# A change to a kernel

A Trainium2 kernel in raw Bass. Each change is traced through the code before it is run; then its result is given, and at the end why.

## The inputs

From the reference program:

~~~python
kernel_name = 'mk_seq_postln_d2_jaxref_r4_9a4b2d'
~~~

The reference program's inputs, by name, type and shape:

~~~text
L0_attn_x: float32 [2, 2048, 256]
L0_attn_rms1_w: float32 [256]
L0_attn_rms2_w: float32 [256]
L0_attn_in_proj_w: float32 [1024, 256]
L0_attn_conv_w: float32 [512, 4]
L0_attn_conv_b: float32 [512]
L0_attn_x_proj_w: float32 [48, 512]
L0_attn_dt_proj_w: float32 [512, 16]
L0_attn_dt_proj_b: float32 [512]
L0_attn_A_log: float32 [512, 16]
L0_attn_D_skip: float32 [512]
L0_attn_out_proj_w: float32 [256, 512]
L0_attn_fc1_w: float32 [512, 256]
L0_attn_fc1_b: float32 [512]
L0_attn_fc2_w: float32 [512, 512]
L0_attn_fc2_b: float32 [512]
L0_attn_fc3_w: float32 [256, 512]
L0_attn_fc3_b: float32 [256]
L0_ffn_Wr: float32 [256, 8]
L0_ffn_Wg: float32 [8, 256, 128]
L0_ffn_Wu: float32 [8, 256, 128]
L0_ffn_Wd: float32 [8, 128, 256]
L0_ffn_Sg: float32 [256, 256]
L0_ffn_Su: float32 [256, 256]
L0_ffn_Sd: float32 [256, 256]
L0_ffn_expert_bias: float32 [8]
L1_attn_Wq: float32 [256, 256]
L1_attn_Wk: float32 [256, 256]
L1_attn_Wv: float32 [256, 256]
L1_attn_Wo: float32 [256, 256]
L1_ffn_ln_g: float32 [256]
L1_ffn_ln_b: float32 [256]
L1_ffn_w_qkv_l: float32 [256, 1536]
L1_ffn_w_out_l: float32 [512, 256]
L1_ffn_null_q: float32 [256]
L1_ffn_rt_q: float32 [1, 256]
L1_ffn_rt_kv: float32 [1, 256]
L1_ffn_rms_g: float32 [256]
L1_ffn_w_q_h: float32 [256, 512]
L1_ffn_w_kv_h: float32 [256, 8, 128]
L1_ffn_null_kv: float32 [2, 8, 64]
L1_ffn_w_out_h: float32 [512, 256]
~~~

## The kernel

This version passes the check below. Parts that the changes do not touch are left out, as marked.

~~~python
import math
from contextlib import ExitStack
import concourse.bass as bass
from concourse import mybir
F32 = mybir.dt.float32
BF16 = mybir.dt.bfloat16
F32R = mybir.dt.float32r
I32 = mybir.dt.int32
U32 = mybir.dt.uint32
ALU = mybir.AluOpType
ACT = mybir.ActivationFunctionType
AXX = mybir.AxisListType.X
P = 128
D = 256
DH = D // P
BATCH, SEQ = 2, 2048
# ... lines 17 to 357 left out
        def since(eng, sem, count):
            if count > 0:
                eng.wait_ge(S[sem], count)
# ... lines 361 to 1135 left out
                    for mm in range(2):
                        drives(2 * (Q * i + q) + mm)
                    for mm in range(2):
                        if mm == 1 and Q * i + q + 1 < Q * GROUPS:
                            bs_came(Q * i + q + 1)
                        scans(2 * (Q * i + q) + mm)
                        if (q, mm) == (1, 1) and one:
                            gate(i - 1, 1)
                        if (q, mm) == (3, 1) and i == LAST:
                            statistic(i - 2, 0)
                        if (q, mm) == (5, 1) and two and i < LAST:
                            statistic(i - 2, 0)
                        if (q, mm) == (7, 0) and i == LAST:
                            statistic(i - 2, 1)
                        if (q, mm) == (10, 1) and two and i < LAST:
                            statistic(i - 2, 1)
                        if (q, mm) == (19, 1):
                            gate(i, 0)
                        if (q, mm) == (21, 1) and two and i < LAST:
                            statistic(i - 2, 2)
                        if (q, mm) == (23, 0) and i == LAST:
                            statistic(i - 2, 2)
                        if (q, mm) == (23, 1) and i == LAST:
                            statistic(i - 2, 3)
                        if (q, mm) == (23, 1) and two and i < LAST:
                            statistic(i - 2, 3)
                        if (q, mm) == (24, 0) and i == LAST:
                            variances(i - 2)
                        if (q, mm) == (26, 0) and two and i < LAST:
                            variances(i - 2)
                        if (q, mm) == (29, 0) and i == LAST:
                            statistic(i - 1, 0)
                        if (q, mm) == (30, 0) and i == LAST:
                            statistic(i - 1, 1)
                        if (q, mm) == (30, 0) and i == LAST:
                            statistic(i - 1, 2)
                        if (q, mm) == (31, 0) and i == LAST:
                            statistic(i - 1, 3)
                        if (q, mm) == (31, 1) and i == LAST:
                            variances(i - 1)
            def first_dt(m):
                dve.wait_ge(S["first_w"], m + 1)
                v.scalar_tensor_tensor(out=ex[:, m, :], in0=ln[:, m, :], scalar=neg_one[:, :], in1=ex[:, m, :], op0=ALU.add, op1=ALU.subtract)\
                 .then_inc(S["first_rest"] if m == 0 else S["rest_done"], 1)
                dve.wait_ge(S["first_log"], m + 1)
                dve.wait_ge(S["first_rest"] if m == 0 else S["rest_done"], 1)
                v.scalar_tensor_tensor(out=ln[:, m, :], in0=dt[:, m, :], scalar=ln_one[:, :], in1=ex[:, m, :], op0=ALU.add, op1=ALU.subtract)\
                 .then_inc(S["first_log_full"] if m == 0 else S["log_full"], 1)
                dve.wait_ge(S["dt_abs"], m + 1)
                dve.wait_ge(S["first_log_full"] if m == 0 else S["log_full"], 1)
                v.tensor_tensor(out=dt[:, m, :], in0=ramp[:, m, :], in1=ln[:, m, :], op=ALU.add).then_inc(S["first_dt"] if m == 0 else S["dt_done"], 1)
                dve.wait_ge(S["first_dt"] if m == 0 else S["dt_done"], 1)
                v.tensor_tensor(out=weight[m][:, :], in0=dt[:, m, :], in1=u[:, m, :], op=ALU.mult).then_inc(S["w_moved"], 1)
            dve.wait_ge(S["made"], MADE)
            dve.wait_ge(S["w_first"], FIRST)
            for m in range(MB):
                for k in range(CONV):
                    v.tensor_scalar(tap_of(m, k), K["ident"][:, :], conv_w[:, m, k:k + 1], None, ALU.mult).then_inc(S["taps_made"], 1)
            for m in range(MB):
                v.tensor_scalar(diag_skip[:, m, :], K["ident"][:, :], skip[:, m:m + 1], None, ALU.mult).then_inc(S["diags"], 1)
            for m in ON_DVE:
                for k in range(CONV - 1):
                    first_tap(m, k)
            dve.wait_ge(S["ln_one"], 1)
            first_dt(0)
            first_dt(1)
            bs_came(0)
            for i in range(GROUPS):
                body(i)
            gate(LAST, 1)
E = 8
FE = 128
FS = 256
UNITS = FS // P
SUNITS = GROUPS * UNITS
FRONT_GROUPS = 3
FRONT = UNITS * FRONT_GROUPS
NT = SEQ // P
NB = 2 * NT + E - 1
PAIRS_OF = -(-NB // 2)
ALL_PAIRS = BATCH * PAIRS_OF
LCH = 8
CHUNKS_OF = 2 * NT // LCH
XRING, ERING, CRING = 16, 3, 16
LATE_GROUPS = (GROUPS - 2, GROUPS - 1)
MOMENTS, NORMALS = {8: 3, 11: 4, 13: 5}, {11: 3, 14: 4, 15: 5}
# ... lines 1222 to 1227 stand in the diff
def back_extras(u):
    return {9: (("sx", 0, 0), ("sx", 0, 1)), 10: (("sq", 0, 0), ("sq", 0, 1)), 11: (("sk", 0, 0), ("sk", 0, 1)),
            SUNITS - 1: tuple(("sv", 0, a) for a in range(GT))}.get(u, ())
def blocks_of(q):
    return min(2, NB - 2 * (q % PAIRS_OF))
FIRST_UNITS = (("xT", 0, 0), ("xT", 0, 1), ("xT", 1, 0), ("xT", 1, 1))
OPENING_UNITS = FIRST_UNITS + (("lg", 0, 0), ("xT", 2, 0), ("xT", 2, 1), ("lg", 1, 0),
                               ("xT", 3, 0), ("xT", 3, 1), ("lg", 2, 0), ("lg", 3, 0))
def moe_turns():
    order = [(unit, k % 2) for k, unit in enumerate(OPENING_UNITS)]
    order += [(front_extras(u, at), 1) for u in range(FRONT) for at in range(3) if front_extras(u, at)]
    order += [((kind, b, 0), 0) for b in range(BATCH) for kind in ("cnt", "list")]
    order += [(unit, k % 2) for k, unit in enumerate(unit for u in range(FRONT, SUNITS) for unit in back_extras(u))]
    found = {}
    for bank in range(2):
        mine = [unit for unit, at in order if at == bank]
        for turn, unit in enumerate(mine):
            found[unit] = (bank, turn, mine[turn - 1] if turn else None)
    return found
def moe_emptied(kind, i, k):
    return {"xT": ("xT_full", DH * i + k + 1), "lg": ("logit_out", i + 1), "cnt": ("cnt_used", i + 1), "list": ("lists_full", i + 1),
            "sx": ("sx_full", k + 1), "sq": ("sq_low", k + 1), "sk": ("sk_low", k + 1), "sv": ("sv_full", k + 1)}[kind]
def moe_phase(nc, X, K, Wr, Wg, Wu, Wd, Sg, Su, Sd, expert_bias):
    K["experts"] = (Wr, Wg, Wu, Wd, Sg, Su, Sd, expert_bias)
def experts_block(nc, X, K, I, T):
    Wr, Wg, Wu, Wd, Sg, Su, Sd, expert_bias = K["experts"]
    with ExitStack() as ctx:
        A = Alloc(nc, ctx, "moe")
        flat = lambda a: a[:, :, :].rearrange("p m q -> p (m q)")
        halves = lambda a: a.rearrange("p (h t) -> p h t", h=DH)
        wr, ebias = A.sb("wr", [P, DH, E]), A.sb("ebias", [P, E])
        ws, sd = A.sb("ws", [P, UNITS, 2, DH, P]), A.sb("sd", [P, UNITS, D])
        table = T["V"][:, :, :, :].rearrange("p n h d -> p (n h d)")
        EW = E * 2 * FE
        gu_in = table[:, 0:DH * EW].rearrange("p (h e c f) -> p h e c f", h=DH, e=E, c=2)
        dn_in = table[:, DH * EW:DH * EW + E * D].rearrange("p (e d) -> p e d", e=E)
        later = K["wqkv"][:, :, :].rearrange("p h e -> p (h e)")
        silu, prod = ([later[:, (2 * n + k) * GN:(2 * n + k + 1) * GN] for k in range(2)] for n in range(2))
        xT = [T["qh"], T["ql"], T["kh"], A.sb("xT3", [P, DH, GN]), T["xT"], A.sb("xT5", [P, DH, GN]), A.sb("xT6", [P, DH, GN]), halves(later[:, 4 * GN:6 * GN])]
        xrow = [nc.dram_tensor(f"token_rows{b}", (SEQ, D), F32).ap() for b in range(BATCH)]
        erow = [nc.dram_tensor(f"expert_rows{b}", (NB * P, D), F32).ap() for b in range(BATCH)]
        wide = T["wide"]
        x_ring = [wide[:, k * 2 * D:(k + 1) * 2 * D].bitcast(F32).rearrange("p (b d) -> p b d", b=2) for k in range(XRING)]
        c_ring = [wide[:, (XRING + k) * 2 * D:(XRING + k + 1) * 2 * D].bitcast(F32).rearrange("p (s d) -> p s d", s=2) for k in range(CRING)]
        xbT = [flat(T["qh"])[:, k * GN:(k + 1) * GN].rearrange("p (b h r) -> p b h r", b=2, h=DH) for k in range(2)]
        sil, hid = ([flat(T["ql"])[:, (2 * n + k) * D:(2 * n + k + 1) * D].rearrange("p (b f) -> p b f", b=2) for k in range(2)] for n in range(2))
        hT = [flat(T["kl"])[:, k * D:(k + 1) * D].rearrange("p (b r) -> p b r", b=2) for k in range(2)]
        eo = [flat(T["kh"])[:, 0:GN], flat(T["kh"])[:, GN:2 * GN], flat(T["kl"])[:, GN:2 * GN]]
        hot_r = [flat(T[n]).bitcast(BF16).rearrange("p (j r) -> p j r", j=LCH) for n in ("wq", "wk")]
        vb = [flat(T[n]).bitcast(BF16)[:, 0:LCH * NB * 2].rearrange("p (j k c) -> p j k c", j=LCH, c=2) for n in ("wv", "wo")]
        hot_b = A.sb("hot_b", [P, LCH, NB], BF16)
        before, ones = A.sb("before", [P, P], BF16), A.sb("all", [P, P], BF16)
        rank, go_on = A.sb("rank", [P, NT, E]), A.sb("go_on", [P, E, NT])
        iota_r, iota_b, steps, one8 = A.sb("iota_r", [P, P]), A.sb("iota_b", [P, NB]), A.sb("steps", [P, NT]), A.sb("one8", [P, E])
        ptok, ttok = A.sb("ptok", [P, 1]), A.sb("ttok", [P, NT])
        lg, eq, key, first, second = (A.sb(n, [P, NT, E]) for n in ("lg", "eq", "key", "first", "second"))
        both, incl, pos, over_n = A.sb("both", [P, E, NT], BF16), A.sb("incl", [P, E, NT]), A.sb("pos", [P, E, NT]), A.sb("over_n", [P, E, NT])
        m1, m2, km, th = (A.sb(n, [P, NT]) for n in ("m1", "m2", "km", "th"))
        nb, upto, base = (A.sb(n, [P, E]) for n in ("nb", "upto", "base"))
        past, expert = A.sb("past", [1, NB, E]), A.sb("expert", [1, NB])
        posf, rf, bf = (A.sb(n, [P, 2, NT]) for n in ("posf", "rf", "bf"))
        ru, bu = (A.sb(n, [P, 2, NT], U32) for n in ("ru", "bu"))
        p1, p2 = ([A.sb(f"{n}_{b}", [P, NT]) for b in range(BATCH)] for n in ("p1", "p2"))
        posu = [A.sb(f"posu{b}", [P, 2, NT], U32) for b in range(BATCH)]
        listu = [A.sb(f"listu{b}", [P, NB], U32) for b in range(BATCH)]
        etab = [A.sb(f"etab{b}", [1, NB], U32) for b in range(BATCH)]
        stat = [A.sb(f"stat{k}", [P, GT, 6]) for k in range(2)]
        mv, rstd = ([A.sb(f"{n}{k}", shape) for k in range(2)] for n, shape in (("mv", [P, GT, 2]), ("rstd", [P, GT])))
        pg, pu, po = ([A.ps(f"{n}{k}") for k in range(2)] for n in ("pg", "pu", "po"))
        bank = [A.ps(f"bank{k}") for k in range(2)]
        ph = bank[1]
        S = {n: A.sem(n) for n in (
            "thin_in", "shared_in", "gu_in", "dn_in", "spill0", "spill1", "consts", "xT_full", "logit_out", "route", "gap", "tanh", "weights", "both_full",
            "cnt_used", "hot_full", "listed", "lists_full", "etab_full", "gated", "upped", "silued", "prod_done", "downed", "x_added",
            "xb_turned", "xb_copied", "gu_done", "sil_done", "h_done", "h_turned", "hT_full", "eo_done", "eo_copied",
            "mix", "combined", "late_var", "late_root", "late_done", "var_done", "rstd_done", "x_done", "made", "ones", "ones_in", "next_in",
            "sx_full", "sq_high", "sq_low", "sk_high", "sk_low", "sv_full")}
        placed = [A.sem(f"placed{s}") for s in range(2)]
        bank_full = [A.sem(f"bank{k}_full") for k in range(2)]
        xg_in = [A.sem(f"xg_in{k}") for k in range(XRING)]
        cg_in = [A.sem(f"cg_in{k}") for k in range(CRING)]
        eo_out = [A.sem(f"eo_out{k}") for k in range(ERING)]
        TURN = moe_turns()
        block = ctx.enter_context(nc.Block())
        CONSTS, MADE = 13, 2
        LAST_FRONT = ("lg", GROUPS - 1, 0)
        def since(eng, sem, count):
            if count > 0:
                eng.wait_ge(S[sem], count)
        def stored(eng, pairs):
            for k in range(ERING):
                if len(range(k, pairs, ERING)):
                    eng.wait_ge(eo_out[k], 16 * len(range(k, pairs, ERING)))
        @block.sync
        def _(sp):
            sp.dma_start(wr[:, :, :], Wr.rearrange("(h p) e -> p h e", p=P)).then_inc(S["thin_in"], 16)
            sp.dma_start(ebias[:, :], expert_bias.unsqueeze(0).to_broadcast([P, E])).then_inc(S["thin_in"], 16)
            for n in range(UNITS):
                for c, src in enumerate((Sg, Su)):
                    sp.dma_start(ws[:, n, c, :, :], src[n]).then_inc(S["shared_in"], 16)
            sp.dma_start(sd[:, :, :], Sd.rearrange("(n p) d -> p n d", p=P)).then_inc(S["shared_in"], 16)
            sp.dma_start(xrow[0].rearrange("(t p) d -> p t d", p=P), X[:, 0:NT, :]).then_inc(S["spill0"], 16)
            for h in range(DH):
                for c, src in enumerate((Wg, Wu)):
                    sp.dma_start(gu_in[:, h, :, c, :], src[:, h, :, :]).then_inc(S["gu_in"], 16)
            sp.dma_start(dn_in, Wd.rearrange("e f d -> f e d")).then_inc(S["dn_in"], 16)
            sp.wait_ge(S["late_done"], GT)
            sp.dma_start(xrow[1].rearrange("(t p) d -> p t d", p=P), X[:, NT:2 * NT, :]).then_inc(S["spill1"], 16)
            for q in range(ALL_PAIRS):
                b, k = divmod(q, PAIRS_OF)
                if q == PAIRS_OF:
                    sp.wait_ge(S["lists_full"], BATCH)
                    for n in "qkvo":
                        sp.dma_start(T["w" + n][:, :, :], I["L1_attn_W" + n].rearrange("(h p) e -> p h e", p=P)).then_inc(S["next_in"], 16)
                sp.wait_ge(S["eo_copied"], q + 1)
                n = blocks_of(q)
                sp.dma_start(erow[b][2 * k * P:(2 * k + n) * P, :].rearrange("(c p) d -> p c d", p=P),
                             eo[q % ERING][:, 0:n * D].rearrange("p (c d) -> p c d", c=n)).then_inc(eo_out[q % ERING], 16)
            sp.wait_ge(S["sq_low"], DH)
            for k, (at, src) in enumerate(((0, T["qh"]), (SD, T["qh"]), (2 * SD, T["ql"]))):
                for s in range(2):
                    if k:
                        sp.wait_ge(placed[s], 16 * k)
                    sp.dma_start(T["QP0"][64 * s + at:64 * s + at + SD, :, :].bitcast(F32), src[:, s, :]).then_inc(placed[s], 16)
            sp.wait_ge(S["sk_low"], DH)
            sp.wait_ge(S["ones"], 1)
            sp.wait_ge(S["xb_turned"], ALL_PAIRS)
            for s in range(2):
                for half in range(2):
                    at = 64 * s + SROWS - 1
                    sp.dma_start(T["KP"][at:at + 1, :, half * GN:(half + 1) * GN].bitcast(F32), table[0:SH // 2, 6 * GN:7 * GN])\
                      .then_inc(S["ones_in"], 16)
            for k, (at, src) in enumerate(((0, T["kh"]), (SD, T["kl"]), (2 * SD, T["kh"]))):
                for s in range(2):
                    sp.wait_ge(placed[s], 16 * (3 + k))
                    sp.dma_start(T["KP"][64 * s + at:64 * s + at + SD, :, 0:GN].bitcast(F32), src[:, s, :]).then_inc(placed[s], 16)
            sp.wait_ge(S["thin_in"], 32)
            sp.wait_ge(S["shared_in"], 80)
            sp.wait_ge(S["gu_in"], 64)
            sp.wait_ge(S["dn_in"], 16)
            sp.wait_ge(S["spill0"], 16)
            sp.wait_ge(S["spill1"], 16)
            sp.wait_ge(S["next_in"], 64)
            sp.wait_ge(S["ones_in"], 64)
            stored(sp, ALL_PAIRS)
            for s in range(2):
                sp.wait_ge(placed[s], 96)
        @block.gpsimd
        def _(pool):
            g = nc.gpsimd
            ready = Steps(pool, S["consts"])
            ready.then(g.iota(rank[:, :, :], pattern=[[0, NT], [-1, E]], base=E, channel_multiplier=0, allow_small_or_imprecise_dtypes=True))
            ready.then(g.memset(before[:, :], 1.0))
            ready.then(g.memset(ones[:, :], 1.0))
            ready.then(g.memset(one8[:, :], 1.0))
            ready.then(g.iota(iota_r[:, :], pattern=[[1, P]], base=0, channel_multiplier=0, allow_small_or_imprecise_dtypes=True))
            ready.then(g.iota(iota_b[:, :], pattern=[[1, NB]], base=0, channel_multiplier=0, allow_small_or_imprecise_dtypes=True))
            ready.then(g.iota(steps[:, :], pattern=[[P, NT]], base=0, channel_multiplier=0, allow_small_or_imprecise_dtypes=True))
            ready.then(g.iota(ttok[:, :], pattern=[[P, NT]], base=0, channel_multiplier=0, allow_small_or_imprecise_dtypes=True))
            ready.then(g.iota(ptok[:, :], pattern=[[0, 1]], base=0, channel_multiplier=1, allow_small_or_imprecise_dtypes=True))
            ready.then(g.memset(go_on[:, :, :], 1.0))
            ready.chain(g.memset(T["band"][:, :], 0.0))
            ready.then(g.memset(go_on[:, :, 0], 0.0))
            ready.chain(g.affine_select(out=before[:, :], in_=before[:, :], compare_op=ALU.is_gt, fill=0.0, base=0, pattern=[[1, P]],
                                        channel_multiplier=-1))
            ready.chain(g.affine_select(out=T["band"][:, :], in_=T["band"][:, :], compare_op=ALU.is_ge, fill=-BIG, base=-1,
                                        pattern=[[1, KEYS]], channel_multiplier=-1))
            ready.then(g.affine_select(out=T["band"][:, :], in_=T["band"][:, :], compare_op=ALU.is_ge, fill=-BIG, base=P,
                                       pattern=[[-1, KEYS]], channel_multiplier=1))
            pool.wait_ge(S["late_var"], 1)
            g.tensor_tensor(out=rstd[1][:, :], in0=mv[1][:, :, 1], in1=K["neghalf"][:, 0:GT], op=ALU.pow).then_inc(S["late_root"], 1)
            def fetch(q):
                b, k = divmod(q, PAIRS_OF)
# ... lines 1401 to 1407 stand in the diff
            def collect(m):
# ... lines 1409 to 1415 stand in the diff
            def root(j):
                pool.wait_ge(S["var_done"], j + 1)
                since(pool, "x_done", GT * (j - 1))
                g.tensor_tensor(out=rstd[j % 2][:, :], in0=mv[j % 2][:, :, 1], in1=K["neghalf"][:, 0:GT], op=ALU.pow).then_inc(S["rstd_done"], 1)
            ahead = ALL_PAIRS - 4
            for q in range(ahead):
                fetch(q)
            for m in range(TILES):
                collect(m)
                if m < ALL_PAIRS - ahead:
                    fetch(ahead + m)
                if m in ROOTS:
                    root(ROOTS.index(m))
        @block.tensor
        def _(pe):
            t = nc.tensor
            def take(*unit):
                b, turn_, before_ = TURN[unit]
                if before_:
                    name, count_ = moe_emptied(*before_)
                    pe.wait_ge(S[name], count_)
                return bank[b]
            def fill(ins, *unit):
                ins.then_inc(bank_full[TURN[unit][0]], 1)
            def extra(kind, i, k):
                to = take(kind, i, k)
                if kind == "xT":
                    if i == GROUPS - 1:
                        pe.wait_ge(S["late_done"], GT)
                    for a in range(GT):
                        ins = t.transpose(to[:, a * P:(a + 1) * P], X[:, i * GT + a, k * P:(k + 1) * P], K["ident"][:, :])
                if kind == "lg":
                    pe.wait_ge(S["xT_full"], DH * (i + 1))
                    for a in range(GT):
                        for hh in range(DH):
                            ins = t.matmul(to[:, a * E:(a + 1) * E], xT[i][:, hh, a * P:(a + 1) * P], wr[:, hh, :],
                                           start=(hh == 0), stop=(hh == DH - 1))
                if kind == "cnt":
                    pe.wait_ge(S["both_full"], i + 1)
                    pe.wait_ge(S["consts"], CONSTS)
                    counted = both[:, :, :].rearrange("p e t -> p (e t)")
                    t.matmul(to[:, 0:P], before[:, :], counted, start=True, stop=True)
                    ins = t.matmul(to[:, P:2 * P], ones[:, :], counted, start=True, stop=True)
                if kind == "sx":
                    if k == 0:
                        pe.wait_ge(S["hT_full"], ALL_PAIRS)
                        pe.wait_ge(S["x_done"], GT)
                    for a in range(GT):
                        ins = t.transpose(to[:, a * P:(a + 1) * P], X[:, a, k * P:(k + 1) * P], K["ident"][:, :])
                if kind in ("sq", "sk"):
                    pe.wait_ge(S["next_in"], 64)
                    pe.wait_ge(S["sx_full"], DH)
                    w_ = T["wq" if kind == "sq" else "wk"]
                    for hh in range(DH):
                        ins = t.matmul(to[:, :], w_[:, hh, k * P:(k + 1) * P], T["xT"][:, hh, :], start=(hh == 0), stop=(hh == DH - 1))
                if kind == "sv":
                    for hh in range(DH):
                        ins = t.matmul(to[:, 0:D], T["xT"][:, hh, k * P:(k + 1) * P], T["wv"][:, hh, :], start=(hh == 0), stop=(hh == DH - 1))
                fill(ins, kind, i, k)
            def list_chunk(b, c):
                if c == 0:
                    take("list", b, 0)
                pe.wait_ge(S["hot_full"], CHUNKS_OF * b + c + 1)
                for j in range(LCH):
                    ins = t.matmul(bank[0][:, 0:2 * NB], hot_r[c % 2][:, j, :], vb[c % 2][:, j, :, :].rearrange("p k c -> p (k c)"),
                                   start=(c == 0 and j == 0), stop=(c == CHUNKS_OF - 1 and j == LCH - 1))
                if c < CHUNKS_OF - 1:
                    ins.then_inc(S["listed"], 1)
                else:
                    fill(ins, "list", b, 0)
            def gate(u):
                g_, n = divmod(u, UNITS)
                if u == 0:
                    pe.wait_ge(S["shared_in"], 80)
                if n == 0:
                    pe.wait_ge(S["xT_full"], DH * (g_ + 1))
                since(pe, "silued", u - 1)
                if u == FRONT:
                    pe.wait_ge(S["xb_copied"], ALL_PAIRS)
                for hh in range(DH):
                    ins = t.matmul(pg[u % 2][:, :], ws[:, n, 0, hh, :], xT[g_][:, hh, :], start=(hh == 0), stop=(hh == DH - 1))
                ins.then_inc(S["gated"], 1)
            def up(u):
                g_, n = divmod(u, UNITS)
                since(pe, "prod_done", u - 1)
                if u in (FRONT, FRONT + 1):
                    pe.wait_ge(S["h_done"], ALL_PAIRS - FRONT - 1 + u)
                for hh in range(DH):
                    ins = t.matmul(pu[u % 2][:, :], ws[:, n, 1, hh, :], xT[g_][:, hh, :], start=(hh == 0), stop=(hh == DH - 1))
                ins.then_inc(S["upped"], 1)
            def down(g_):
                pe.wait_ge(S["prod_done"], UNITS * (g_ + 1))
                for half in range(2):
                    since(pe, "x_added", 2 * (g_ - 1) + half + 1)
                    if g_ == FRONT_GROUPS and half == 0:
                        pe.wait_ge(S["eo_copied"], ALL_PAIRS)
                    for a in range(2):
                        at = (2 * half + a) * P
                        for n in range(UNITS):
                            ins = t.matmul(po[half][:, a * D:(a + 1) * D], prod[n][:, at:at + P], sd[:, n, :], start=(n == 0), stop=(n == UNITS - 1))
                    ins.then_inc(S["downed"], 1)
            def turn_rows(q):
                pe.wait_ge(xg_in[q % XRING], 16 * sum(blocks_of(k) for k in range(q % XRING, q + 1, XRING)))
                since(pe, "xb_copied", q - 1)
                if q < 2:
                    pe.wait_ge(S["silued"], FRONT - 1 + q)
                for c in range(blocks_of(q)):
                    for hh in range(DH):
                        at = (DH * c + hh) * P
# ... lines 1525 to 1542 stand in the diff
                        ins = t.matmul(pu[q % 2][:, c * D:(c + 1) * D], xbT[q % 2][:, c, hh, :], mine, start=(hh == 0), stop=(hh == DH - 1))
                ins.then_inc(S["gu_done"], 1)
            def turn_hidden(q):
                pe.wait_ge(S["h_done"], q + 1)
                if q == 0:
                    name, count_ = moe_emptied(*LAST_FRONT)
                    pe.wait_ge(S[name], count_)
                since(pe, "hT_full", q - 1)
                for c in range(blocks_of(q)):
                    at = (2 * (q % 2) + c) * P
                    ins = t.transpose(ph[:, at:at + P], hid[q % 2][:, c, :], K["ident"][:, :])
                ins.then_inc(S["h_turned"], 1)
            def downs(q):
                pe.wait_ge(S["hT_full"], q + 1)
                if q == 0:
                    pe.wait_ge(S["dn_in"], 16)
                if q < 2:
                    pe.wait_ge(S["x_added"], 2 * FRONT_GROUPS - 1 + q)
                since(pe, "eo_copied", q - 1)
                for c in range(blocks_of(q)):
                    mine = table[:, DH * EW:DH * EW + E * D][:, bass.ds(where[q, c], D)]
                    ins = t.matmul(po[q % 2][:, c * D:(c + 1) * D], hT[q % 2][:, c, :], mine, start=True, stop=True)
                ins.then_inc(S["eo_done"], 1)
            def middle(q):
                if q == 3:
                    extra("cnt", 1, 0)
                if 6 <= q < 6 + CHUNKS_OF:
                    list_chunk(1, q - 6)
            for unit in OPENING_UNITS:
                if unit == ("lg", 0, 0):
                    gate(0)
                    up(0)
                    pe.wait_ge(S["thin_in"], 32)
                extra(*unit)
            def front_extra(u, at):
                if front_extras(u, at):
                    extra(*front_extras(u, at))
            for u in range(1, FRONT):
                gate(u)
                front_extra(u, 0)
                if u == 3:
                    list_chunk(0, 1)
                if u == 4:
                    list_chunk(0, 3)
                up(u)
                front_extra(u, 1)
                if u == 1:
                    extra("cnt", 0, 0)
                if u % 2 == 0 and u:
                    down(u // 2 - 1)
                if u == 2:
                    list_chunk(0, 0)
                if u == 5:
                    turn_rows(0)
                front_extra(u, 2)
# ... lines 1598 to 1607 stand in the diff
                if 0 <= q - 1 < ALL_PAIRS:
                    turn_hidden(q - 1)
                if q + 2 < ALL_PAIRS:
                    turn_rows(q + 2)
                if 0 <= q - 2 < ALL_PAIRS:
                    downs(q - 2)
                middle(q)
            for u in range(FRONT + 1, SUNITS):
                gate(u)
                up(u)
                if u % 2 == 0:
                    down(u // 2 - 1)
                if u == SUNITS - 1:
                    down(GROUPS - 1)
                for unit in back_extras(u):
                    extra(*unit)
        @block.scalar
        def _(act):
            a_ = nc.scalar
            a_.preload_act_table_set("silu_and_others")
            def filled(*unit):
                b, turn_, before_ = TURN[unit]
                act.wait_ge(bank_full[b], turn_ + 1)
                return bank[b]
            def x_turned(i, m):
                src = filled("xT", i, m)
                a_.activation(xT[i][:, m, :], src[:, :], ACT.Copy).then_inc(S["xT_full"], 1)
            def chances(b):
                act.wait_ge(S["gap"], b + 1)
                a_.activation(th[:, :], km[:, :], ACT.Tanh, scale=0.5).then_inc(S["tanh"], 1)
            def gates(u):
                act.wait_ge(S["gated"], u + 1)
                since(act, "prod_done", u - 1)
                a_.activation(silu[u % 2][:, :], pg[u % 2][:, :], ACT.Silu).then_inc(S["silued"], 1)
            def rows_turned(q):
                act.wait_ge(S["xb_turned"], q + 1)
                since(act, "gu_done", q - 1)
                if q == 0:
                    act.wait_ge(S["upped"], 2)
                n = blocks_of(q)
                a_.activation(xbT[q % 2][:, 0:n, :, :].rearrange("p c h r -> p (c h r)"), pg[q % 2][:, 0:n * D], ACT.Copy).then_inc(S["xb_copied"], 1)
            def silus(q):
                act.wait_ge(S["gu_done"], q + 1)
                since(act, "h_done", q - 1)
                if q == 0:
                    act.wait_ge(S["upped"], 4)
                src = pu[q % 2][:, :].rearrange("p (c t f) -> p c t f", c=2, t=2)
                n = blocks_of(q)
                a_.activation(sil[q % 2][:, 0:n, :], src[:, 0:n, 0, :], ACT.Silu).then_inc(S["sil_done"], 1)
            def out_rows(q):
                act.wait_ge(S["eo_done"], q + 1)
                if q == 0:
                    act.wait_ge(S["upped"], FRONT)
                if q >= ERING:
                    act.wait_ge(eo_out[q % ERING], 16 * (q // ERING))
                n = blocks_of(q)
                a_.activation(eo[q % ERING][:, 0:n * D], po[q % 2][:, 0:n * D], ACT.Copy).then_inc(S["eo_copied"], 1)
            def next_turned(m):
                src = filled("sx", 0, m)
                act.wait_ge(S["upped"], 10)
                a_.activation(T["xT"][:, m, :], src[:, :], ACT.Copy).then_inc(S["sx_full"], 1)
            def next_values(a):
                src = filled("sv", 0, a)
                act.wait_ge(S["made"], MADE)
                a_.activation(T["V"][:, a, :, 0:SD], src[:, 0:D].rearrange("p (h d) -> p h d", d=SD), ACT.Copy).then_inc(S["sv_full"], 1)
            def turned(unit):
                if unit and unit[0] == "xT":
                    x_turned(*unit[1:])
            for unit in OPENING_UNITS:
                if unit == ("lg", 0, 0):
                    gates(0)
                turned(unit)
            chances(0)
            for u in range(1, FRONT):
                gates(u)
                for at in range(3):
                    turned(front_extras(u, at))
            rows_turned(0)
            rows_turned(1)
            for q in range(ALL_PAIRS + 2):
                if q < ALL_PAIRS:
                    silus(q)
                if q == ALL_PAIRS:
                    gates(FRONT)
                if q + 2 < ALL_PAIRS:
                    rows_turned(q + 2)
                if 0 <= q - 2 < ALL_PAIRS:
# ... lines 1695 to 1705 left out
        def _(dve):
            v = nc.vector
            st, mix = Steps(dve, S["route"]), Steps(dve, S["mix"])
            added, mixed = Steps(dve, S["x_added"]), Steps(dve, S["combined"])
# ... lines 1710 to 1713 left out
            def logits(i):
                src = filled("lg", i, 0)
                at = i % (GROUPS // BATCH) * GT
                v.tensor_tensor(out=lg[:, at:at + GT, :], in0=src[:, 0:GT * E].rearrange("p (j e) -> p j e", e=E), in1=each(ebias[:, :], GT),
                                op=ALU.add).then_inc(S["logit_out"], 1)
            def best(one_hot, m):
                st.chain(v.tensor_reduce(m[:, :], lg[:, :, :], AXX, ALU.max))
                st.chain(v.tensor_tensor(out=eq[:, :, :], in0=lg[:, :, :], in1=over(m[:, :], E), op=ALU.is_equal))
                st.chain(v.tensor_tensor(out=key[:, :, :], in0=eq[:, :, :], in1=rank[:, :, :], op=ALU.mult))
                st.chain(v.tensor_reduce(km[:, :], key[:, :, :], AXX, ALU.max))
                st.chain(v.tensor_tensor(out=one_hot[:, :, :], in0=key[:, :, :], in1=over(km[:, :], E), op=ALU.is_equal))
# ... lines 1725 to 1740 left out
            def route_places(b):
# ... lines 1742 to 1744 left out
                st.then(v.tensor_tensor(out=over_n[:, :, :], in0=over(incl[:, :, NT - 1], NT), in1=each(steps[:, :], E), op=ALU.is_gt))
# ... lines 1746 to 1752 left out
                st.chain(v.scalar_tensor_tensor(out=pos[:, :, :], in0=over(base[:, :], NT), scalar=float(P), in1=pos[:, :, :],
# ... lines 1754 to 1766 left out
            def list_chunk(b, c):
                s, lo = divmod(c * LCH, NT)
# ... lines 1769 to 1781 left out
            def experts_of(b):
                st.chain(v.tensor_tensor(out=past[:, :, :], in0=over(iota_b[0:1, :], E), in1=each(base[0:1, :], NB), op=ALU.is_ge))
                st.chain(v.tensor_reduce(expert[:, :], past[:, :, :], AXX, ALU.add))
                v.tensor_scalar(etab[b][:, :], expert[:, :], -1.0, float(D), ALU.add, ALU.mult).then_inc(S["etab_full"], 1)
# ... lines 1786 to 1820 left out
            def adds(g_):
                dve.wait_ge(S[f"spill{g_ * GT // NT}"], 16)
                for half in range(2):
                    some = slice(g_ * GT + 2 * half, g_ * GT + 2 * half + 2)
                    dve.wait_ge(S["downed"], 2 * g_ + half + 1)
                    if g_ >= FRONT_GROUPS:
                        since(dve, "combined", mixed.n)
# ... lines 1828 to 1830 left out
            def hidden(q):
# ... lines 1832 to 1834 left out
                n = blocks_of(q)
                v.tensor_tensor(out=hid[q % 2][:, 0:n, :], in0=sil[q % 2][:, 0:n, :], in1=src[:, 0:n, 1, :], op=ALU.mult).then_inc(S["h_done"], 1)
            def hidden_turned(q):
                dve.wait_ge(S["h_turned"], q + 1)
                since(dve, "eo_done", q - 1)
                at, n = 2 * (q % 2) * P, blocks_of(q)
                v.tensor_copy(hT[q % 2][:, 0:n, :], ph[:, at:at + n * P].rearrange("p (c r) -> p c r", c=n)).then_inc(S["hT_full"], 1)
            def combine(m):
                b, t_ = divmod(m, NT)
                dve.wait_ge(cg_in[m % CRING], 32 * (m // CRING + 1))
# ... lines 1845 to 1847 left out
                mix.chain(v.scalar_tensor_tensor(out=X[:, m, :], in0=c_ring[m % CRING][:, 0, :], scalar=p1[b][:, t_:t_ + 1], in1=X[:, m, :],
                                                 op0=ALU.mult, op1=ALU.add))
                v.scalar_tensor_tensor(out=X[:, m, :], in0=c_ring[m % CRING][:, 1, :], scalar=p2[b][:, t_:t_ + 1], in1=X[:, m, :],
                                       op0=ALU.mult, op1=ALU.add).then_inc(S["combined"], 1)
                mixed.n += 1
            def moments(j):
                dve.wait_ge(S["combined"], GT * (j + 1))
# ... lines 1855 to 1867 left out
            def collected(m):
                combine(m)
                if m % GT == GT - 1 and m < NT - 1:
# ... lines 1871 to 1873 left out
            def next_split(kind, m):
                src = filled("s" + kind, 0, m)
                if kind == "k":
                    stored(dve, ALL_PAIRS)
# ... lines 1878 to 1880 left out
            def next_made():
                made = Steps(dve, S["made"])
                dve.wait_ge(S["eo_done"], ALL_PAIRS)
# ... lines 1884 to 1917 left out
            for q in range(ALL_PAIRS + 2):
                if 0 <= q - 1 < ALL_PAIRS:
                    hidden_turned(q - 1)
                if q < ALL_PAIRS:
                    hidden(q)
                if q == ALL_PAIRS:
# ... lines 1924 to 1926 left out
                if 0 <= q - LATE < NT:
                    collected(q - LATE)
            for m in range(ALL_PAIRS + 2 - LATE, NT):
# ... lines 1930 to 1996 left out
def sliding_phase(nc, X, K, I):
# ... lines 1998 to 2000 left out
    with ExitStack() as ctx:
        A = Alloc(nc, ctx, "both")
        T = {n: A.sb(n, [P, DH, GN]) for n in ("xT", "qh", "ql", "kh", "kl")}
# ... lines 2004 to 2006 left out
        T["QP0"], wide = A.sb("QP0", [P, SH // 2, GN], F32R), A.sb("wide", [P, KEYS_ + 2 * QUERIES], F32R)
        T["wide"] = wide[:, :]
        T["KP"] = wide[:, 0:KEYS_].rearrange("p (i t) -> p i t", i=SH // 2)
        for k in range(1, QR):
            T[f"QP{k}"] = wide[:, KEYS_ + (k - 1) * QUERIES:KEYS_ + k * QUERIES].rearrange("p (i t) -> p i t", i=SH // 2)
# ... lines 2012 to 2047 left out
        def since(eng, sem, count):
            if count > 0:
                eng.wait_ge(S[sem], count)
# ... lines 2051 to 2502 left out
def light_phase(nc, X, K, I, R, out):
    T = BT
    with ExitStack() as ctx:
# ... lines 2506 to 2528 left out
        ones, before = A.sb("ones", [P, P]), A.sb("before", [P, P])
# ... lines 2530 to 2606 left out
        wide = lambda a: over(a[:, :], T)
# ... lines 2608 to 2615 left out
        def since(eng, sem, count):
            if count > 0:
                eng.wait_ge(S[sem], count)
# ... lines 2619 to 3320 left out
        def _(dve):
# ... lines 3322 to 3399 left out
            def route_move(i):
# ... lines 3401 to 3405 left out
                st.then(tt(out=d[:, :, :], in0=s[:, :, :], in1=wide(na), op=ALU.min))
                st.chain(v.tensor_scalar(mlow[:, :], na[:, :], 0.0, None, ALU.min))
                tt(out=d[:, :, :], in0=d[:, :, :], in1=wide(mlow), op=ALU.subtract).then_inc(S["moved"], 1)
# ... lines 3409 to 3413 left out
            def route_keys():
                st.chain(tt(out=s[:, :, :], in0=s[:, :, :], in1=wide(na), op=ALU.subtract))
# ... lines 3416 to 3433 left out
            def route_flags():
                st.chain(tt(out=lt[:, :, :], in0=key[:, :, :], in1=wide(cut), op=ALU.is_lt))
                st.chain(v.tensor_reduce(part[:, :], lt[:, :, :], AXX, ALU.add))
                tt(out=eq[:, :, :], in0=key[:, :, :], in1=wide(cut), op=ALU.is_equal).then_inc(S["flagged"], 1)
# ... lines 3438 to 3700 left out
def lay_out(inputs, np):
# ... lines 3702 to 3705 left out
    for name in ("L0_ffn_Wg", "L0_ffn_Wu"):
        a[name] = a[name].reshape(E, DH, P, FE).transpose(2, 1, 0, 3)
# ... lines 3708 to 3742 left out
~~~

## The check

Each version is built for the chip and then run in the instruction-level simulator with its race detector on. The run must end, and the outputs must be finite and agree with the reference within bounds. A version can fail by a data race, a semaphore race, a deadlock, NaN or inf, wrong values, a read of memory that it has not written, or a refusal by the build. The simulator fills memory that was never written with NaN and refuses most reads of bytes that still belong to an earlier tile. The race detector takes semaphore waits and drains, with what follows from them, as order. Queue order serves between TensorE's matmuls and transposes, except in the row-tile case below; on another engine it does not order a compute instruction's write after an earlier compute instruction's read, whatever the distance. It also counts as data races, when nothing orders them, two engines on one PSUM bank and 32-partition quadrant, reads included; two matmuls from different row tiles of one tiling mode into one bank and quadrant; and two Pool instructions in which different Q7 cores both read or both write the same 16 partitions, the cores being counted from each operand's start partition. A wait on an engine's compute instruction covers its earlier compute instructions. Most reads of SBUF or PSUM bytes last written under another tensor's name are refused, padding included.

## Change 1, to the kernel above

~~~diff
--- before.py
+++ after.py
@@ -1222,6 +1222,10 @@
 ROOTS = (5, 9, 13, 22, 29, 31)
 COLLECTED = {9: (16,), 10: (17, 18), 11: (19, 20), 12: (21, 22, 23), 13: (24, 25), 14: (26, 27, 28), 15: (29, 30, 31)}
 LATE = 27
+def fetched_ahead(q):
+    return min(XRING, 4 + max(0, q - PAIRS_OF) // 2)
+def collected_ahead(m):
+    return 4 if m < NT else 6
 def front_extras(u, at):
     return {(2, 0): ("xT", 4, 0), (2, 1): ("xT", 4, 1), (2, 2): ("xT", 5, 0), (3, 0): ("lg", 4, 0), (3, 1): ("xT", 5, 1), (3, 2): ("lg", 5, 0),
             (4, 0): ("xT", 6, 0), (4, 1): ("xT", 6, 1), (4, 2): ("lg", 6, 0), (5, 0): ("xT", 7, 0), (5, 1): ("xT", 7, 1), (5, 2): ("lg", 7, 0)}.get((u, at))
@@ -1401,7 +1405,7 @@
                 if k == 0:
                     pool.wait_ge(S["lists_full"], b + 1)
                     pool.wait_ge(S[f"spill{b}"], 16)
-                since(pool, "xb_turned", q - XRING + 1)
+                since(pool, "xb_turned", q - fetched_ahead(q) + 1)
                 for c in range(blocks_of(q)):
                     at = bass.IndirectOffsetOnAxis(ap=listu[b][:, 2 * k + c:2 * k + c + 1], axis=0)
                     g.indirect_dma_start(out=x_ring[q % XRING][:, c, :], out_offset=None, in_=xrow[b], in_offset=at).then_inc(xg_in[q % XRING], 16)
@@ -1409,7 +1413,7 @@
                 b, t = divmod(m, NT)
                 if t == 0:
                     stored(pool, (b + 1) * PAIRS_OF)
-                since(pool, "combined", m - CRING + 1)
+                since(pool, "combined", m - collected_ahead(m) + 1)
                 for s in range(2):
                     at = bass.IndirectOffsetOnAxis(ap=posu[b][:, s, t:t + 1], axis=0)
                     g.indirect_dma_start(out=c_ring[m % CRING][:, s, :], out_offset=None, in_=erow[b], in_offset=at).then_inc(cg_in[m % CRING], 16)
@@ -1525,18 +1529,19 @@
                         ins = t.transpose(pg[q % 2][:, at:at + P], x_ring[q % XRING][:, c, hh * P:(hh + 1) * P], K["ident"][:, :])
                 ins.then_inc(S["xb_turned"], 1)
             where = {}
-            def gates_ups(q):
+            def look_up(q):
                 b, k = divmod(q, PAIRS_OF)
                 if k == 0:
                     pe.wait_ge(S["etab_full"], b + 1)
+                for c in range(blocks_of(q)):
+                    where[q, c] = pe.value_load(etab[b][0:1, 2 * k + c:2 * k + c + 1], min_val=0, max_val=(E - 1) * D)
+            def gates_ups(q):
                 if q == 0:
                     pe.wait_ge(S["gu_in"], 64)
                 pe.wait_ge(S["xb_copied"], q + 1)
                 if q < 2:
                     pe.wait_ge(S["prod_done"], FRONT - 1 + q)
                 since(pe, "h_done", q - 1)
-                for c in range(blocks_of(q)):
-                    where[q, c] = pe.value_load(etab[b][0:1, 2 * k + c:2 * k + c + 1], min_val=0, max_val=(E - 1) * D)
                 for c in range(blocks_of(q)):
                     for hh in range(DH):
                         mine = table[:, hh * EW:(hh + 1) * EW][:, bass.ds(where[q, c], 2 * FE)]
@@ -1598,10 +1603,13 @@
                 if u == 3:
                     list_chunk(0, 2)
             down(FRONT_GROUPS - 1)
+            look_up(0)
             turn_rows(1)
             for q in range(ALL_PAIRS + 2):
                 if q < ALL_PAIRS:
                     gates_ups(q)
+                if q + 1 < ALL_PAIRS:
+                    look_up(q + 1)
                 if q == ALL_PAIRS:
                     gate(FRONT)
                     up(FRONT)
~~~

### Trace

1. The hunks, in order.
 - `fetched_ahead` and `collected_ahead`: new pure Python functions over q and m.
 - `fetch`: the lag of the `xb_turned` wait, which guards `x_ring`.
 - `collect`: the lag of the `combined` wait, which guards `c_ring`.
 - `look_up(q)`: takes the `etab_full` wait and the `value_load`s of `etab` out of `gates_ups`.
 - PE loop: `look_up(0)` before `turn_rows(1)`, and `look_up(q + 1)` after `gates_ups(q)`.

2. Sizes. NT = 16, NB = 39, PAIRS_OF = 20, ALL_PAIRS = 40, `ahead` = 36. `blocks_of` is 2, and 1 for q = 19 and 39. TILES is taken as 32, from ROOTS and COLLECTED ending at 31.

3. Can a narrower fetch window overwrite a live slot? The slot stays `q % XRING`. The lag is 4 for q ≤ 21, 11 at q = 35, 12 at 36 and 37, 13 at 38 and 39, never above 16. Each wait is at least as strong as the old `q - 15`: the previous user q-16 has been turned. The `xg_in` totals are untouched. Slot safety holds.

4. Can the tighter fetch wait lock Pool and PE? `fetch(4)` wants `xb_turned` 1, from `turn_rows(0)` at u = 5, needing only `fetch(0)`. `fetch(5)` wants 2, from `turn_rows(1)`. In the loop, `turn_rows(q + 2)` needs `fetch(q + 2)`, which asks at most for `turn_rows(q - 2)`, two trips earlier. `fetch(35)` wants 25, from `turn_rows(24)` on trip 22. Pool then reaches `collect(0)` before DVE must have it at `q - LATE` = 0, trip 27. No cycle here.

5. Fetches 36 to 39 sit behind `collect(0)` to `collect(3)`. Those collects have lag 4, so `m - 3` ≤ 0 and `since` emits nothing; `collect(0)` wants the first 20 pairs stored, the last by `downs(19)` on trip 21. `fetch(39)` wants 27, from `turn_rows(26)` on trip 24. All come before DVE's trip 27.

6. Collect window: slot `m % CRING`, lag 4 or 6, below 16, so the old reader is finished. `collect(4)` wants `combined` 1, `collect(15)` 12, `collect(16)` 11, `collect(31)` 26. The drop in demand at 16 is harmless because the count only rises.

7. Do the roots make a cycle with it? `root(0)` follows `collect(5)`, which wants `combined` 2; even if normalising starts straight after `combine(3)`, 4 are done. `root(1)` follows `collect(9)`, wanting 6 against 8; `root(2)` follows `collect(13)`, wanting 10 against 12. Later, `root(3)` needs `collect(22)`, wanting 17: tile 16 is at u = 9, NORMALS 3 at u = 11. `root(4)` needs `collect(29)`, wanting 24: tile 23 is at u = 12, NORMALS 4 at 14. `root(5)` needs `collect(31)`, wanting 26: tile 25 is at u = 13, NORMALS 5 at 15. Each increment has an earlier DVE place, taking the table keys as unit numbers; the calling lines are left out.

8. Are `etab` bytes ready at the earlier read? `experts_of` writes `etab[b]` and increments `etab_full`; `look_up` waits for `b + 1` at q = 0 and 20, and other loads follow on the same PE sequencer. Every printed write is before that increment. Two separate tables mean batch 1 does not overwrite batch 0's.

9. Could the earlier wait hang PE? `look_up(0)` now precedes only `turn_rows(1)`; no printed DVE wait names `xb_turned`. `look_up(20)` moves to trip 19, ahead of `turn_hidden(18)`. That hangs only if DVE makes `etab[1]` after `hidden_turned(18)`. The call is left out. Batch 1 counting is at PE trip 3, its list chunks at trips 6 to 9, and `turn_rows(20)` on trip 18 already needs the lists, so a late table would be surprising, though it is not printed.

10. Does a moved value get lost? `where` is keyed by `(q, c)`; `gates_ups(q)` and `downs(q - 2)` find their keys. The last `look_up` is q = 39, guarded by `q + 1 < ALL_PAIRS`. `gates_ups` no longer uses `b` or `k`. Loaded values live over one more pair, from six to eight registers; the Trainium skill does not say a register limit, and eight is a small number.

11. PSUM and operands: no matmul, bank or shape changes, and the `h_done`, `xb_copied` and `prod_done` waits remain in `gates_ups`.

12. The forecast is a pass. The riskiest new access is the `etab[1]` load on trip 19, covered by `pe.wait_ge(S["etab_full"], b + 1)`; the remaining doubt is a deadlock from the unprinted place of `experts_of(1)`, or register pressure.

Verdict before the run: it passes the check (chance of passing: 88 in 100).

### Result

The version passed the check.

## Why change 1 passed

A near version deadlocked:

~~~text
DeadlockException: Deadlock detected!
simulate(): machine quiescent with 5 timeline(s) still parked — deadlock:
  Core 0: PE waits for DVE, DVE waits for PL, PL waits for PE.
  Core 0: PE is stuck at I-16505 (EventSemaphore, just before kernel.py:1554): moe_h_done (Sem129) is 28 and must be >= 29. DVE I-18258 (TensorTensor, kernel.py:1840) would add 1, but comes 6 instructions after I-18249, where DVE is stuck; 11 more instructions would add to it.
[cut]
~~~

From that version to this one:

~~~diff
--- before.py
+++ after.py
@@ -1217,5 +1217,5 @@
 LCH = 8
 CHUNKS_OF = 2 * NT // LCH
-XRING, ERING, CRING, CFROM = 4, 3, 5, 16
+XRING, ERING, CRING = 16, 3, 16
 LATE_GROUPS = (GROUPS - 2, GROUPS - 1)
 MOMENTS, NORMALS = {8: 3, 11: 4, 13: 5}, {11: 3, 14: 4, 15: 5}
@@ -1223,4 +1223,8 @@
 COLLECTED = {9: (16,), 10: (17, 18), 11: (19, 20), 12: (21, 22, 23), 13: (24, 25), 14: (26, 27, 28), 15: (29, 30, 31)}
 LATE = 27
+def fetched_ahead(q):
+    return min(XRING, 4 + max(0, q - PAIRS_OF) // 2)
+def collected_ahead(m):
+    return 4 if m < NT else 6
 def front_extras(u, at):
     return {(2, 0): ("xT", 4, 0), (2, 1): ("xT", 4, 1), (2, 2): ("xT", 5, 0), (3, 0): ("lg", 4, 0), (3, 1): ("xT", 5, 1), (3, 2): ("lg", 5, 0),
@@ -1269,5 +1273,5 @@
         wide = T["wide"]
         x_ring = [wide[:, k * 2 * D:(k + 1) * 2 * D].bitcast(F32).rearrange("p (b d) -> p b d", b=2) for k in range(XRING)]
-        c_ring = [wide[:, (CFROM + k) * 2 * D:(CFROM + k + 1) * 2 * D].bitcast(F32).rearrange("p (s d) -> p s d", s=2) for k in range(CRING)]
+        c_ring = [wide[:, (XRING + k) * 2 * D:(XRING + k + 1) * 2 * D].bitcast(F32).rearrange("p (s d) -> p s d", s=2) for k in range(CRING)]
         xbT = [flat(T["qh"])[:, k * GN:(k + 1) * GN].rearrange("p (b h r) -> p b h r", b=2, h=DH) for k in range(2)]
         sil, hid = ([flat(T["ql"])[:, (2 * n + k) * D:(2 * n + k + 1) * D].rearrange("p (b f) -> p b f", b=2) for k in range(2)] for n in range(2))
@@ -1402,5 +1406,5 @@
                     pool.wait_ge(S["lists_full"], b + 1)
                     pool.wait_ge(S[f"spill{b}"], 16)
-                since(pool, "xb_turned", q - XRING + 1)
+                since(pool, "xb_turned", q - fetched_ahead(q) + 1)
                 for c in range(blocks_of(q)):
                     at = bass.IndirectOffsetOnAxis(ap=listu[b][:, 2 * k + c:2 * k + c + 1], axis=0)
@@ -1410,5 +1414,5 @@
                 if t == 0:
                     stored(pool, (b + 1) * PAIRS_OF)
-                since(pool, "combined", m - CRING + 1)
+                since(pool, "combined", m - collected_ahead(m) + 1)
                 for s in range(2):
                     at = bass.IndirectOffsetOnAxis(ap=posu[b][:, s, t:t + 1], axis=0)
~~~

The easiest place to break is Pool's queue. `collect(0)` stands behind `fetch(35)`, and DVE needs `collect(0)` on trip 27, the first with `collected(q - LATE)`. Here `fetched_ahead(35)` is 4 + 15 // 2 = 11, so `fetch(35)` waits for `xb_turned` 25. `turn_rows(24)` gives that on PE trip 22.

The near version had `q - XRING + 1` with XRING 4, so `fetch(35)` wanted 32, given by `turn_rows(31)` on trip 29. On that trip `turn_hidden(28)` comes first and waits `h_done` 29. The message has PE stuck at 29 with 28 reached. `hidden(28)` is DVE's trip 28, behind `combine(0)` on trip 27, which waits on `cg_in` for `collect(0)`, behind `fetch(35)`. This matches "PE waits for DVE, DVE waits for PL, PL waits for PE"; the Pool and DVE lines are likely, since the message does not print them. The rule, from code and message: a queued instruction cannot pass a wait ahead of it.

The longer lead is safe for data because `x_ring` has 16 slots and the lag peaks at 13, so the slot's last user, q - 16, has been turned.

On a chip. No chip run of this version is shown, and a pass in the simulator leaves that open.

The trace in hindsight. The forecast was right. Step 4 decided it, with `fetch(35)` wanting 25 from trip 22; step 5 added the fetches between the collects. Step 4 is false in "two trips earlier": `turn_rows(q - 2)` runs on trip q - 4, four trips earlier. It is also false in "needing only `fetch(0)`": `turn_rows(0)` waits as well for `silued` 5. Neither changes the conclusion. Steps 7 and 9 rested on left-out lines: the DVE calls for normalising and for `experts_of(1)`. The pass settles, for the simulator, the open doubts of a deadlock at `look_up(20)` and of too few registers for the loaded values. The trace closed the real risk without showing the cycle that a lag of 4 at `fetch(35)` would make.

To carry over. When the lag of a prefetch wait on a shared queue changes, take the last prefetch queued before another consumer's first transfer, and check that the count it waits for is reached without that consumer's progress.
